# Late-round count folding moved from the vector engine to GpSimd, with register-held wait targets and new semaphores

A Trainium2 kernel in raw Bass, reviewed for correctness before it was run.

## The reference

~~~python
import numpy as np
import jax
import jax.numpy as jnp
def _softmax(x, axis=-1):
    return jax.nn.softmax(x, axis=axis)
def _gelu(x):
    return jax.nn.gelu(x, approximate=True)
def _silu(x):
    return jax.nn.silu(x)
def _sigmoid(x):
    return jax.nn.sigmoid(x)
def _layernorm(x, axis=-1, eps=1e-05):
    m = jnp.mean(x, axis=axis, keepdims=True)
    v = jnp.var(x, axis=axis, keepdims=True)
    return (x - m) / jnp.sqrt(v + eps)
def _scatter_add(tgt, idx, src, axis=0):
    return tgt.at[idx].add(src)
def _segment_sum(src, seg, n):
    return jax.ops.segment_sum(src, seg, n)
kernel_name = 'mk_adj_preln_d1_adj_r2_c5be2c'
def setup_inputs(seed: int=0):
    np.random.seed(seed)
    _w = jnp.asarray
    def _rec_inputs():
        import jax
        import jax.numpy as jnp
        _gk = jax.random.key(seed)
        x = -0.0005146 + 1 * jax.random.normal(jax.random.fold_in(_gk, 1), (8, 1024, 128), jnp.float32)
        _w = (1.0 + jnp.arange(1024, dtype=jnp.float32)) ** (-0.5)
        _w = _w / _w.mean()
        _pij = jnp.clip(0.015625 * _w[:, None] * _w[None, :], 0.0, 1.0)
        _a = jax.random.uniform(jax.random.fold_in(_gk, 2), (8, 1024, 1024)) < _pij
        adj = _a.astype(jnp.int32)
        return (x, adj)
    x, adj = _rec_inputs()
    def _L0_gnn_setup():
        import jax, jax.numpy as jnp
        import numpy as np
        B, N, C, OUT, S = (4, 1024, 128, 128, 25)
        DENSITY = 0.008
        key = jax.random.key(seed)
        kA, kX, kW = jax.random.split(key, 3)
        A = jax.random.bernoulli(kA, DENSITY, (B, N, N)).astype(jnp.int32)
        X = jax.random.normal(kX, (B, N, C), dtype=jnp.float32)
        W = jax.random.normal(kW, (2 * C, OUT), dtype=jnp.float32) * np.float32(1.0 / np.sqrt(2 * C))
        b = jnp.zeros((OUT,), dtype=jnp.float32)
        return {'A': A, 'X': X, 'W': W, 'b': b}
    _L0_gnn_all = _L0_gnn_setup()
    _L0_gnn_in = {k: v for k, v in _L0_gnn_all.items() if k in ('W', 'b')}
    del _L0_gnn_all
    return {'x': x, 'adj': adj, 'L0_gnn_W': _L0_gnn_in['W'], 'L0_gnn_b': _L0_gnn_in['b']}
def reference(x, adj, L0_gnn_W, L0_gnn_b):
    import jax
    import jax.numpy as jnp
    def _L0_gnn_ref(A, X, W, b):
        import jax, jax.numpy as jnp
        import numpy as np
        B, N, C, OUT, S = (4, 1024, 128, 128, 25)
        DENSITY = 0.008
        mask = A != 0
        neg_inf = jnp.float32(-jnp.inf)
        pri = -jnp.arange(N, dtype=jnp.float32)
        scores = jnp.where(mask, pri, neg_inf)
        vals, idx = jax.lax.top_k(scores, S)
        valid = vals > neg_inf
        feats = jax.vmap(lambda x, i: x[i])(X, idx)
        feats = jnp.where(valid[..., None], feats, neg_inf)
        agg = feats.max(axis=2)
        degree = mask.sum(axis=-1)
        agg = jnp.where((degree <= S)[..., None], jnp.maximum(agg, 0.0), agg)
        h = jnp.concatenate([X, agg], axis=-1)
        out = jax.nn.relu(jnp.einsum('bnf,fo->bno', h, W) + b)
        return out
    h = jnp.maximum(_layernorm(x, axis=-1), 0.0)
    x = x + _L0_gnn_ref(adj, h, L0_gnn_W, L0_gnn_b)
    return x
_drawn_inputs = setup_inputs
def setup_inputs(seed=0):
    import zlib
    import numpy as np
    out = dict(_drawn_inputs(seed))
    spreads = {'L0_gnn_b': (0.0, 0.1)}
    factors = {}
    for name, (base, spread) in spreads.items():
        noise = np.random.default_rng([zlib.crc32(name.encode()), seed]).standard_normal(out[name].shape)
        drawn = base * np.exp(spread * noise) if base else spread * noise
        out[name] = jnp.asarray(drawn.astype(out[name].dtype))
    for name, factor in factors.items():
        out[name] = (out[name] * factor).astype(out[name].dtype)
    return out
~~~

## The kernel before

This version passed the check below.

~~~python
from contextlib import ExitStack
import concourse.bass as bass
from concourse import mybir
F32 = mybir.dt.float32
F16 = mybir.dt.float16
BF16 = mybir.dt.bfloat16
I32 = mybir.dt.int32
ALU = mybir.AluOpType
ACT = mybir.ActivationFunctionType
AX = mybir.AxisListType
P = 128
NEIGHBOURS = 25
BASE = 4
EPS = 1e-5
SCALE = 4096.0
BIG = 128.0
def build(nc, x, adj, W, b, out):
    B, N, C = x.shape
    K = N // P
    ROWS = 512
    Q = ROWS // P
    GROUPS = B * N // ROWS
    PER_BATCH = N // ROWS
    UNROLL = 2 * PER_BATCH
    ITERS = GROUPS // UNROLL
    PAIRS = K // 2
    HALF = K // 2
    PART = P // 4
    USES = BASE * PAIRS
    READ = USES - 2
    def spread_over(first, last):
        return [[k for k in range(K) if use == first + k * (last - first + 1) // K] for use in range(USES)]
    LATE_WITH, PREFIX_WITH, RANK_WITH = spread_over(5, 8), spread_over(5, 12), spread_over(9, 13)
    LATE_HOT_USES, COUNT_USE, MASK_USES = (10, 11), 9, (4, 9)
    STATS_USES, MOMENTS_USE, SPREAD_USE, GAIN_USE = (4, 5), 6, 7, 8
    CHAINS, LINK = 4, 2
    SKEWS = 16 * (2 * CHAINS - 1)
    TURNS = K // 2
    FIRST_RING = 2 * TURNS + K
    RING = 2 * K + TURNS
    LATE_AT, RANK_AT, TURN_AT = 0, K, 2 * K
    assert C == P and K == 8 and PER_BATCH == 2 and BASE == 4
    assert RING % 2 == 0 and FIRST_RING % 2 == 0
    adj_v = adj.rearrange("b (h p q) j -> (b h) p (q j)", p=P, q=Q)
    xres_v = x.rearrange("b (h p q) c -> (b h) p (q c)", p=P, q=Q)
    out_v = out.rearrange("b (h p q) c -> (b h) p (q c)", p=P, q=Q)
    x_v = x.rearrange("b (p k) c -> b p (k c)", k=K)
    with ExitStack() as ctx:
        def sb(name, shape, dt):
            return ctx.enter_context(nc.sbuf_tensor(name, shape, dt))
        def psum(name, shape, dt):
            return ctx.enter_context(nc.psum_tensor(name, shape, dt))
        def sem(name):
            return ctx.enter_context(nc.semaphore(name))
        ones = sb("ones", [P, P], BF16)
        eye = sb("eye", [P, P], BF16)
        eye32 = sb("eye32", [P, P], F32)
        upto = sb("upto", [P, P], BF16)
        before = sb("before", [P, P], BF16)
        rank_w = sb("rank_w", [P, P], BF16)
        minus_w = sb("minus_w", [P, P], BF16)
        numbers = sb("numbers", [P, 32], F32)
        numbers_i = sb("numbers_i", [P, 32], I32)
        half_w = sb("half_w", [P, P], BF16)
        half_ones = sb("half_ones", [P, P], BF16)
        late_bias = sb("late_bias", [P, K], F32)
        late_bias_i = sb("late_bias_i", [P, K], I32)
        bias_late = sb("bias_late", [P, 1], F32)
        bias_cut = sb("bias_cut", [P, 1], F32)
        bias_big = sb("bias_big", [P, 1], F32)
        bias_eps = sb("bias_eps", [P, 1], F32)
        bias_in = sb("bias_in", [3, C], F32)
        bias_part = sb("bias_part", [3, 3, C], BF16)
        bias_rest = sb("bias_rest", [3, 2, C], F32)
        bias_sum = sb("bias_sum", [3, 3, C], BF16)
        bias_parts = sb("bias_parts", [3, Q * C], BF16)
        w_in = sb("w_in", [P, 2, C], F32)
        w_scaled = sb("w_scaled", [P, 2, C], F32)
        adj_in = sb("adj_in", [P, 2, Q * N], I32)
        mask = sb("mask", [P, Q, N], BF16)
        mask_t = sb("mask_t", [P, K, ROWS], BF16)
        past = sb("past", [P, K, ROWS], BF16)
        rank = sb("rank", [P, 2, K, ROWS], BF16)
        late = sb("late", [P, K, ROWS], BF16)
        late_skew = sb("late_skew", [P, K, ROWS], BF16)
        late_rank = sb("late_rank", [P, K, ROWS], BF16)
        late_most = sb("late_most", [P, 1], F32)
        late_other = sb("late_other", [1, CHAINS], F32)
        late_rounds = sb("late_rounds", [P, 2], I32)
        hot = sb("hot", [P, 3, K, ROWS], F16)
        late_hot = sb("late_hot", [P, K, ROWS], F16)
        x_in = sb("x_in", [P, K, C], F32)
        stats = sb("stats", [P, K, 6], F32)
        moments = sb("moments", [P, K, 2], F32)
        held = sb("held", [P, 4], F32)
        spread = sb("spread", [P, K], F32)
        gain = sb("gain", [P, K], F32)
        h32 = sb("h32", [P, K, C], F32)
        h_hi = sb("h_hi", [P, 2, K, C], F16)
        h_lo = sb("h_lo", [P, 2, K, C], F16)
        hi_skew = sb("hi_skew", [P, 2, K, C], F16)
        lo_skew = sb("lo_skew", [P, 2, K, C], F16)
        h_t = sb("h_t", [P, 2, PER_BATCH, Q, P], F32)
        best = sb("best", [P, 2, 2, 2, ROWS], F32)
        agg_t = sb("agg_t", [P, ROWS], F32)
        xres = sb("xres", [P, 2, Q * C], F32)
        picked = [psum(f"picked{s}", [P, 2, ROWS], F32) for s in range(2)]
        ring = [psum(f"ring{s}", [P, ROWS], F32) for s in range(2)]
        ring16 = [r[:, :].bitcast(BF16).rearrange("p (k r) -> p k r", k=2) for r in ring]
        side = psum("side", [P, ROWS], F32)
        final = psum("final", [P, ROWS], F32)
        adj_loaded = [sem(f"adj_loaded{s}") for s in range(2)]
        xres_loaded = [sem(f"xres_loaded{s}") for s in range(2)]
        stored = [sem(f"stored{s}") for s in range(2)]
        x_loaded = sem("x_loaded")
        weights_loaded = sem("weights_loaded")
        bias_step = sem("bias_step")
        basics_made = sem("basics_made")
        consts_made = sem("consts_made")
        mask_made = sem("mask_made")
        ring_written = sem("ring_written")
        prefix_written = sem("prefix_written")
        past_made = sem("past_made")
        ring_read = sem("ring_read")
        late_made = sem("late_made")
        late_skewed = sem("late_skewed")
        h_skewed = sem("h_skewed")
        count_written = sem("count_written")
        late_reduced = sem("late_reduced")
        rounds_known = sem("rounds_known")
        hot_made = sem("hot_made")
        picked_written = sem("picked_written")
        picked_copied = sem("picked_copied")
        picked_read = sem("picked_read")
        late_hot_made = [sem(f"late_hot_made{s}") for s in range(2)]
        late_written = [sem(f"late_written{s}") for s in range(2)]
        late_read = [sem(f"late_read{s}") for s in range(2)]
        fold_step = sem("fold_step")
        agg_made = sem("agg_made")
        final_written = sem("final_written")
        result_made = sem("result_made")
        stats_made = sem("stats_made")
        moments_made = sem("moments_made")
        spread_made = sem("spread_made")
        gain_made = sem("gain_made")
        centred = sem("centred")
        normed_made = sem("normed_made")
        h_made = sem("h_made")
        lo_made = sem("lo_made")
        h_written = sem("h_written")
        h_turned = sem("h_turned")
        block = ctx.enter_context(nc.Block())
        def over_groups(eng, step):
            with eng.Fori(0, ITERS - 1) as it:
                for u in range(UNROLL):
                    step(it, u)
            for u in range(UNROLL):
                step(ITERS - 1, u)
        def g_of(it, u):
            return it * UNROLL + u
        def batch_of(it, u):
            return it * (UNROLL // PER_BATCH) + u // PER_BATCH
        def at_end(it, u, ahead):
            return isinstance(it, int) and it * UNROLL + u + ahead >= GROUPS
        def ring_of(it, u):
            skipped = TURNS if at_end(it, u, 1) else 0
            return (it * UNROLL + u) * RING + FIRST_RING - skipped
        @block.sync
        def _(sp):
            def load_adj(g, slot):
                sp.dma_start(adj_in[:, slot, :], adj_v[g]).then_inc(adj_loaded[slot], 16)
            def load_xres(g, slot):
                sp.dma_start(xres[:, slot, :], xres_v[g]).then_inc(xres_loaded[slot], 16)
            def load_x(batch):
                sp.dma_start(x_in[:, :, :].rearrange("p k c -> p (k c)"), x_v[batch]).then_inc(x_loaded, 16)
            def skew(dst, src, signal):
                for r in range(CHAINS):
                    turn = LINK * r
                    sp.dma_start(dst[r::CHAINS, turn:K, :], src[r::CHAINS, 0:K - turn, :]).then_inc(signal, 16)
                    if r:
                        sp.dma_start(dst[r::CHAINS, 0:turn, :], src[r::CHAINS, K - turn:K, :]).then_inc(signal, 16)
            def skew_late(g):
                sp.wait_ge(late_made, PAIRS * (g + 1))
                skew(late_skew, late, late_skewed)
            def skew_h(batch, slot):
                sp.wait_ge(h_made, 2 * batch + 2)
                skew(hi_skew[:, slot], h_hi[:, slot], h_skewed)
                sp.wait_ge(lo_made, batch + 1)
                skew(lo_skew[:, slot], h_lo[:, slot], h_skewed)
            load_adj(0, 0)
            load_x(0)
            load_adj(1, 1)
            sp.dma_start(w_in[:, :, :], W.rearrange("(s p) n -> p s n", p=P)).then_inc(weights_loaded, 16)
            for i in range(3):
                sp.dma_start(bias_in[i:i + 1, :], b.rearrange("(a n) -> a n", a=1)).then_inc(weights_loaded, 16)
            load_xres(0, 0)
            for g in (0, 1):
                sp.wait_ge(mask_made, Q * (g + 1))
                load_adj(g + 2, g)
            skew_h(0, 0)
            skew_late(0)
            def step(it, u):
                g = g_of(it, u)
                if not at_end(it, u, 1):
                    sp.wait_ge(result_made, g + 1)
                    load_xres(g + 1, (u + 1) % 2)
                if u % PER_BATCH == 0 and not at_end(it, u, PER_BATCH):
                    sp.wait_ge(normed_made, batch_of(it, u) + 1)
                    load_x(batch_of(it, u) + 1)
                if not at_end(it, u, 1):
                    skew_late(g + 1)
                    if u % PER_BATCH == PER_BATCH - 1:
                        skew_h(batch_of(it, u + 1), ((u + 1) // PER_BATCH) % 2)
                sp.wait_ge(result_made, g + 2)
                sp.dma_start(out_v[g], xres[:, u % 2, :]).then_inc(stored[u % 2], 16)
                sp.wait_ge(stored[u % 2], 16 * (it * (UNROLL // 2) + u // 2 + 1))
                if not at_end(it, u, 4):
                    load_adj(g + 4, u % 2)
            over_groups(sp, step)
        @block.gpsimd
        def _(pool):
            nc.gpsimd.memset(ones[:, :], 1.0).then_inc(basics_made, 1)
            nc.gpsimd.memset(eye32[:, :], 1.0).then_inc(basics_made, 1)
            nc.gpsimd.iota(numbers_i[:, :], pattern=[[1, 32]], base=0, channel_multiplier=0).then_inc(basics_made, 1)
            nc.gpsimd.iota(late_bias_i[:, :], pattern=[[0, CHAINS], [P, LINK]], base=1, channel_multiplier=1).then_inc(basics_made, 1)
            nc.gpsimd.memset(half_ones[:, :], 0.5).then_inc(basics_made, 1)
            nc.gpsimd.memset(bias_cut[:, :], -float(NEIGHBOURS)).then_inc(basics_made, 1)
            nc.gpsimd.memset(bias_big[:, :], -BIG).then_inc(basics_made, 1)
            nc.gpsimd.memset(bias_eps[:, :], EPS).then_inc(basics_made, 1)
            nc.gpsimd.memset(bias_late[:, :], -(BASE + 0.5)).then_inc(basics_made, 1)
            pool.wait_ge(basics_made, 9)
            line = dict(pattern=[[1, P]], channel_multiplier=-1, fill=0.0)
            nc.gpsimd.affine_select(out=eye[:, :], in_=ones[:, :], compare_op=ALU.is_equal, base=0, **line).then_inc(basics_made, 1)
            nc.gpsimd.affine_select(out=upto[:, :], in_=ones[:, :], compare_op=ALU.is_ge, base=0, **line).then_inc(basics_made, 1)
            nc.gpsimd.affine_select(out=before[:, :], in_=ones[:, :], compare_op=ALU.is_gt, base=0, **line).then_inc(basics_made, 1)
            nc.gpsimd.affine_select(out=eye32[:, :], in_=eye32[:, :], compare_op=ALU.is_equal, base=0, **line).then_inc(basics_made, 1)
            def low_part(batch, slot):
                pool.wait_ge(h_made, 2 * batch + 2)
                nc.gpsimd.tensor_tensor(h_lo[:, slot, :, :], h32[:, :, :], h_hi[:, slot, :, :], ALU.subtract).then_inc(lo_made, 1)
            def normalize(batch):
                pool.wait_ge(gain_made, 2 * batch + 2)
                mean = moments[:, :, 0:1].to_broadcast([P, K, C])
                nc.gpsimd.tensor_tensor(h32[:, :, :], x_in[:, :, :], mean, ALU.subtract).then_inc(centred, 1)
                pool.wait_ge(centred, batch + 1)
                scale = gain[:, :].unsqueeze(2).to_broadcast([P, K, C])
                nc.gpsimd.tensor_tensor(h32[:, :, :], h32[:, :, :], scale, ALU.mult).then_inc(normed_made, 1)
            normalize(0)
            low_part(0, 0)
            def step(it, u):
                g = g_of(it, u)
                if not at_end(it, u, 1):
                    if u % PER_BATCH == PER_BATCH - 1:
                        normalize(batch_of(it, u + 1))
                        low_part(batch_of(it, u + 1), ((u + 1) // PER_BATCH) % 2)
            over_groups(pool, step)
        @block.scalar
        def _(act):
            act.wait_ge(basics_made, 10)
            def turned_mask(at, n):
                act.wait_ge(ring_written, at + n + 1)
                nc.scalar.activation(mask_t[:, 2 * n:2 * n + 2, :], ring16[n % 2], ACT.Abs).then_inc(ring_read, 1)
            def make_mask(q, slot, loaded, turned):
                act.wait_ge(adj_loaded[slot], loaded)
                act.wait_ge(ring_written, turned)
                nc.scalar.activation(mask[:, q, :], adj_in[:, slot, q * N:(q + 1) * N], ACT.Sign).then_inc(mask_made, 1)
            def stage(at, k, dst, bias):
                act.wait_ge(ring_written, at + k + 1)
                nc.scalar.activation(dst[:, k, :], ring[k % 2][:, :], ACT.Relu, bias=bias).then_inc(ring_read, 1)
            def find_past(g, k):
                act.wait_ge(prefix_written, g * K + k + 1)
                nc.scalar.activation(past[:, k, :], side[:, :], ACT.Relu, bias=bias_cut[:, 0:1]).then_inc(past_made, 1)
            def find_late(p, s, ranked):
                act.wait_ge(ring_read, ranked)
                nc.scalar.activation(late[:, 2 * p:2 * p + 2, :], rank[:, s, 2 * p:2 * p + 2, :], ACT.Sign,
                                     bias=bias_late[:, 0:1]).then_inc(late_made, 1)
            def spreads(batch):
                act.wait_ge(moments_made, K * batch + K)
                nc.scalar.activation(spread[:, :], moments[:, :, 1], ACT.Sqrt, bias=bias_eps[:, 0:1]).then_inc(spread_made, 1)
            def relu_parts(batch, slot):
                act.wait_ge(normed_made, batch + 1)
                nc.scalar.activation(h_hi[:, slot, :, :], h32[:, :, :], ACT.Relu).then_inc(h_made, 1)
                act.wait_ge(h_made, 2 * batch + 1)
                nc.scalar.activation(h32[:, :, :], h32[:, :, :], ACT.Relu).then_inc(h_made, 1)
            def turned_h(batch, slot):
                dst = h_t[:, slot, :, :, :].rearrange("c h q (a n) -> c n q h a", n=2)
                for n, bank in enumerate((side, final)):
                    act.wait_ge(h_written, 2 * batch + n + 1)
                    nc.scalar.copy(dst[:, n, :, :, :],
                                   bank[:, :].rearrange("c (q h a) -> c q h a", q=Q, h=PER_BATCH)).then_inc(h_turned, 1)
            def first_maxima(g, s, half):
                act.wait_ge(picked_written, g * USES + s + 1)
                nc.scalar.copy(best[:, half, s, :, :], picked[s][:, :, :]).then_inc(picked_copied, 1)
            for n in range(TURNS):
                turned_mask(0, n)
            spreads(0)
            relu_parts(0, 0)
            for k in range(K):
                find_past(0, k)
                if k:
                    stage(TURNS, k - 1, rank[:, 0], bias_big[:, 0:1])
            stage(TURNS, K - 1, rank[:, 0], bias_big[:, 0:1])
            turned_h(0, 0)
            find_late(0, 0, FIRST_RING - TURNS)
            act.wait_ge(consts_made, 5)
            for s in range(2):
                first_maxima(0, s, 0)
            for p in range(1, PAIRS):
                find_late(p, 0, FIRST_RING - TURNS)
            for n in range(TURNS):
                turned_mask(FIRST_RING - TURNS, n)
            def step(it, u):
                g = g_of(it, u)
                at = ring_of(it, u)
                more = not at_end(it, u, 1)
                new_batch = more and u % PER_BATCH == PER_BATCH - 1
                batch, slot = batch_of(it, u + 1), ((u + 1) // PER_BATCH) % 2
                for use in range(PAIRS, USES):
                    if use in MASK_USES and not at_end(it, u, 2):
                        make_mask(MASK_USES.index(use), u % 2, 16 * (it * (UNROLL // 2) + u // 2 + 2), at)
                    for k in LATE_WITH[use]:
                        stage(at + LATE_AT, k, late_rank, late_bias[:, k:k + 1])
                    for k in PREFIX_WITH[use] if more else []:
                        find_past(g + 1, k)
                    for k in RANK_WITH[use] if more else []:
                        stage(at + RANK_AT, k, rank[:, (u + 1) % 2], bias_big[:, 0:1])
                    if use == SPREAD_USE and new_batch:
                        spreads(batch)
                if new_batch:
                    relu_parts(batch, slot)
                if more:
                    for p in range(PAIRS):
                        find_late(p, (u + 1) % 2, at + RANK_AT + 2 * p + 2)
                if new_batch:
                    turned_h(batch, slot)
                if not at_end(it, u, 2):
                    for q in range(len(MASK_USES), Q):
                        make_mask(q, u % 2, 16 * (it * (UNROLL // 2) + u // 2 + 2), at)
                if more:
                    for s in range(2):
                        first_maxima(g + 1, s, (u + 1) % 2)
                if not at_end(it, u, 2):
                    for n in range(TURNS):
                        turned_mask(at + TURN_AT, n)
            over_groups(act, step)
        @block.tensor
        def _(pe):
            def take(at):
                if not isinstance(at, int) or at >= 2:
                    pe.wait_ge(ring_read, at - 1)
            def turn_mask(g, at, n):
                if n == 0:
                    pe.wait_ge(mask_made, Q * (g + 1))
                take(at + n)
                for j in range(2):
                    for q in range(Q):
                        last = nc.tensor.transpose(ring16[n % 2][:, j, q * P:(q + 1) * P], mask[:, q, 2 * n + j::K], eye[:, :])
                last.then_inc(ring_written, 1)
            def accumulate(at, k, terms):
                take(at + k)
                for i, (w, m) in enumerate(terms):
                    last = nc.tensor.matmul(ring[k % 2][:, :], w[:, :], m, start=(i == 0), stop=(i == len(terms) - 1))
                last.then_inc(ring_written, 1)
            def lower_sums(turned):
                for k in range(K):
                    if k % 2 == 0:
                        pe.wait_ge(ring_read, turned + k // 2 + 1)
                    nc.tensor.matmul(side[:, :], before[:, :], mask_t[:, k, :], start=(k == 0), stop=(k == K - 1))
            def prefix_sums(g, k):
                if k:
                    pe.wait_ge(past_made, g * K + k)
                nc.tensor.matmul(side[:, :], eye[:, :], mask_t[:, k, :], start=False, stop=True,
                                 skip_group_check=True).then_inc(prefix_written, 1)
            def ranks(g, at, k):
                pe.wait_ge(past_made, g * K + k + 1)
                accumulate(at, k, [(rank_w, mask_t[:, k, :]), (minus_w, past[:, k, :])])
            def late_ranks(g, at, k):
                if k == 0:
                    pe.wait_ge(late_skewed, SKEWS * (g + 1))
                terms = [(half_w, late_skew[:, k, :])]
                if k % LINK:
                    terms.append((half_ones, late_skew[:, k - 1, :]))
                accumulate(at, k, terms)
            def count(g):
                pe.wait_ge(result_made, g + 1)
                for i in range(LINK):
                    for c in range(CHAINS):
                        last = nc.tensor.matmul(final[c * PART:(c + 1) * PART, :], half_ones[:, 0:PART], late_skew[:, LINK * c + i, :],
                                                start=(i == 0), stop=(i == LINK - 1))
                last.then_inc(count_written, 1)
            def turn_h(batch, first):
                pe.wait_ge(h_made, 2 * batch + 2)
                for n, bank in enumerate((side, final)):
                    if n == 1 and not first:
                        pe.wait_ge(rounds_known, 2 * batch)
                    for j in range(4):
                        last = nc.tensor.transpose(bank[:, j * P:(j + 1) * P], h32[:, 4 * n + j, :], eye32[:, :])
                    last.then_inc(h_written, 1)
            def pick(dst, hi, lo, k, onehot, slot, start, stop):
                nc.tensor.matmul(dst, hi[:, slot, k, :], onehot, start=start, stop=False)
                return nc.tensor.matmul(dst, lo[:, slot, k, :], onehot, start=False, stop=stop)
            def pick_pair(g, use, slot):
                t, p = use // PAIRS, use % PAIRS
                if p == 0:
                    pe.wait_ge(hot_made, g * BASE + t + 1)
                if use in (2, 3):
                    pe.wait_ge(picked_copied, g * 2 + use - 1)
                if use > 3:
                    pe.wait_ge(picked_read, g * READ + use - 3)
                for j in range(2):
                    last = pick(picked[p % 2][:, j, :], h_hi, h_lo, 2 * p + j, hot[:, t % 3, 2 * p + j, :], slot, True, True)
                last.then_inc(picked_written, 1)
            def project(g, it, u, new_batch):
                slot = (u // PER_BATCH) % 2
                pe.wait_ge(result_made, g + 1)
                if u % PER_BATCH == 0:
                    pe.wait_ge(h_turned, 2 * batch_of(it, u) + 2)
                if new_batch:
                    pe.wait_ge(h_turned, 2 * batch_of(it, u + 1) + 2)
                part = u % PER_BATCH
                nc.tensor.matmul(final[:, :], ones[0:3, :], bias_parts[:, :], start=True, stop=False)
                for q in range(Q):
                    nc.tensor.matmul(final[:, q * C:(q + 1) * C], h_t[:, slot, part, q, :], w_scaled[:, 0, :],
                                     start=False, stop=False)
                pe.wait_ge(agg_made, g + 1)
                for q in range(Q):
                    last = nc.tensor.matmul(final[:, q * C:(q + 1) * C], agg_t[:, q * P:(q + 1) * P], w_scaled[:, 1, :],
                                            start=False, stop=(q == Q - 1))
                last.then_inc(final_written, 1)
            def late_round(g, done, r, slot):
                for s in range(2):
                    pe.wait_ge(picked_read, (g + 1) * READ - 1 + s)
                    pe.wait_ge(late_hot_made[s], done + r + 1)
                    pe.wait_ge(late_read[s], done + r + 1)
                    for j in range(2):
                        for i in range(LINK):
                            k = s * HALF + j * LINK + i
                            last = pick(picked[s][:, j, :], hi_skew, lo_skew, k, late_hot[:, k, :], slot, i == 0, i == LINK - 1)
                    last.then_inc(late_written[s], 1)
            rounds_done = pe.alloc_register("pe_rounds_done")
            pe.reg_mov(rounds_done, 0)
            pe.wait_ge(basics_made, 10)
            for n in range(TURNS):
                turn_mask(0, 0, n)
            pe.wait_ge(basics_made, 13)
            lower_sums(0)
            pe.wait_ge(consts_made, 5)
            for k in range(K):
                prefix_sums(0, k)
                if k:
                    ranks(0, TURNS, k - 1)
            ranks(0, TURNS, K - 1)
            turn_h(0, True)
            pe.wait_ge(lo_made, 1)
            for use in range(PAIRS):
                pick_pair(0, use, 0)
            for n in range(TURNS):
                turn_mask(1, FIRST_RING - TURNS, n)
            pe.wait_ge(h_turned, 2)
            pe.wait_ge(consts_made, 10)
            def step(it, u):
                g = g_of(it, u)
                at = ring_of(it, u)
                more = not at_end(it, u, 1)
                slot = (u // PER_BATCH) % 2
                next_slot = ((u + 1) // PER_BATCH) % 2
                new_batch = more and u % PER_BATCH == PER_BATCH - 1
                done = pe.snap(rounds_done)
                for use in range(PAIRS, USES):
                    if use == USES - 1 and u % PER_BATCH == 0:
                        pe.wait_ge(h_skewed, 2 * SKEWS * (batch_of(it, u) + 1))
                    pick_pair(g, use, slot)
                    if use == PAIRS and more:
                        lower_sums(at - TURNS)
                    for k in LATE_WITH[use]:
                        late_ranks(g, at + LATE_AT, k)
                    if K - 1 in LATE_WITH[use]:
                        count(g)
                    for k in PREFIX_WITH[use] if more else []:
                        prefix_sums(g + 1, k)
                    for k in RANK_WITH[use] if more else []:
                        ranks(g + 1, at + RANK_AT, k)
                if new_batch:
                    turn_h(batch_of(it, u + 1), False)
                pe.wait_ge(rounds_known, 1)
                pe.wait_ge(rounds_known, g + 1)
                n = pe.value_load(late_rounds[0:1, u % 2:u % 2 + 1], min_val=1, max_val=NEIGHBOURS)
                with pe.Fori(0, n) as r:
                    late_round(g, done, r, slot)
                pe.reg_add(rounds_done, rounds_done, n)
                done = pe.snap(rounds_done)
                late_round(g, done, 0, slot)
                pe.reg_add(rounds_done, rounds_done, 1)
                if more:
                    done = pe.snap(rounds_done)
                    if new_batch:
                        pe.wait_ge(lo_made, batch_of(it, u + 1) + 1)
                    for use in (0, 1):
                        pe.wait_ge(late_read[use], done + 1)
                        pick_pair(g + 1, use, next_slot)
                if not at_end(it, u, 2):
                    turn_mask(g + 2, at + TURN_AT, 0)
                if more:
                    pick_pair(g + 1, 2, next_slot)
                if not at_end(it, u, 2):
                    turn_mask(g + 2, at + TURN_AT, 1)
                if more:
                    pick_pair(g + 1, 3, next_slot)
                if not at_end(it, u, 2):
                    turn_mask(g + 2, at + TURN_AT, 2)
                    turn_mask(g + 2, at + TURN_AT, 3)
                project(g, it, u, new_batch)
            over_groups(pe, step)
        @block.vector
        def _(dve):
            def make_mask(q, slot, loaded, turned):
                dve.wait_ge(adj_loaded[slot], loaded)
                if turned is not None:
                    dve.wait_ge(ring_written, turned)
                nc.vector.tensor_scalar(mask[:, q, :], adj_in[:, slot, q * N:(q + 1) * N], 0.0, None,
                                        ALU.not_equal).then_inc(mask_made, 1)
            def stats_of(batch, classes):
                dve.wait_ge(x_loaded, 16 * batch + 16)
                for k in classes:
                    nc.vector.bn_stats(stats[:, k, :], x_in[:, k, :]).then_inc(stats_made, 1)
            def moments_of(batch):
                dve.wait_ge(stats_made, K * (batch + 1))
                nc.vector.memset(held[:, 3:4], 0.0)
                for k in range(K):
                    nc.vector.bn_aggr(moments[:, k, :], stats[:, k, :]).then_inc(moments_made, 1)
            def make_gain(batch):
                dve.wait_ge(spread_made, batch + 1)
                nc.vector.reciprocal(gain[:, :], spread[:, :]).then_inc(gain_made, 1)
                dve.wait_ge(gain_made, 2 * batch + 1)
                nc.vector.tensor_scalar(gain[:, :], gain[:, :], SCALE, None, ALU.mult).then_inc(gain_made, 1)
            def make_hot(t, s):
                nc.vector.tensor_scalar(hot[:, (t - 1) % 3, :, :], rank[:, s, :, :], float(t), None,
                                        ALU.is_equal).then_inc(hot_made, 1)
            def count_rounds(g, s):
                dve.wait_ge(count_written, g + 1)
                nc.vector.tensor_reduce(late_most[:, :], final[:, :], AX.X, ALU.max).then_inc(late_reduced, 1)
                dve.wait_ge(late_reduced, (CHAINS + 1) * g + 1)
                for c in range(CHAINS):
                    nc.vector.tensor_scalar(late_other[:, c:c + 1], late_most[c * PART:c * PART + 1, :], LINK * P / 2 - 1, 1.0, ALU.add,
                                            ALU.max).then_inc(late_reduced, 1)
                dve.wait_ge(late_reduced, (CHAINS + 1) * (g + 1))
                nc.vector.tensor_reduce(late_rounds[0:1, s:s + 1], late_other[:, :], AX.X, ALU.max).then_inc(rounds_known, 1)
            def take_pair(g, use, half):
                s = use % 2
                if use < PAIRS:
                    dve.wait_ge(picked_copied, 2 * g + s + 1)
                dve.wait_ge(picked_written, g * USES + use + 1)
                nc.vector.tensor_tensor(best[:, half, s, :, :], picked[s][:, :, :], best[:, half, s, :, :],
                                        ALU.max).then_inc(picked_read, 1)
            def take_late(s, i, done, r):
                dve.wait_ge(late_written[i], done + r + 1)
                nc.vector.tensor_tensor(best[:, s, i, :, :], picked[i][:, :, :], best[:, s, i, :, :],
                                        ALU.max).then_inc(late_read[i], 1)
            def make_late_hot(i, which):
                part = slice(i * HALF, (i + 1) * HALF)
                nc.vector.tensor_scalar(late_hot[:, part, :], late_rank[:, part, :], which, None,
                                        ALU.is_equal).then_inc(late_hot_made[i], 1)
            def finish_group(g, s, loaded):
                dve.wait_ge(final_written, g + 1)
                dve.wait_ge(xres_loaded[s], loaded)
                nc.vector.scalar_tensor_tensor(out=xres[:, s, :], in0=final[:, :], scalar=0.0, in1=xres[:, s, :],
                                               op0=ALU.max, op1=ALU.add).then_inc(result_made, 1)
            rounds_done = dve.alloc_register("dve_rounds_done")
            dve.reg_mov(rounds_done, 0)
            for i, opened in enumerate((result_made, late_read[0], late_read[1])):
                nc.vector.memset(held[:, i:i + 1], 0.0).then_inc(opened, 1)
            for q in range(Q):
                make_mask(q, 0, 16, None)
            stats_of(0, range(K))
            moments_of(0)
            dve.wait_ge(basics_made, 13)
            nc.vector.tensor_copy(numbers[:, :], numbers_i[:, :]).then_inc(consts_made, 1)
            nc.vector.scalar_tensor_tensor(out=rank_w[:, :], in0=eye[:, :], scalar=BIG, in1=upto[:, :], op0=ALU.mult,
                                           op1=ALU.add).then_inc(consts_made, 1)
            nc.vector.tensor_scalar(late_bias[:, :], late_bias_i[:, :], 0.5, -BIG / 2, ALU.mult, ALU.add).then_inc(consts_made, 1)
            dve.wait_ge(consts_made, 2)
            nc.vector.tensor_scalar(half_w[:, :], rank_w[:, :], 0.5, None, ALU.mult).then_inc(consts_made, 1)
            nc.vector.tensor_scalar(minus_w[:, :], eye[:, :], -BIG, None, ALU.mult).then_inc(consts_made, 1)
            make_gain(0)
            for q in range(Q):
                make_mask(q, 1, 16, TURNS)
            dve.wait_ge(ring_read, FIRST_RING - TURNS)
            make_hot(1, 0)
            make_hot(2, 0)
            dve.wait_ge(weights_loaded, 64)
            nc.vector.tensor_scalar(w_scaled[:, :, :], w_in[:, :, :], 1.0 / SCALE, None, ALU.mult).then_inc(consts_made, 1)
            rest = bias_in
            for i in range(3):
                nc.vector.tensor_copy(bias_part[:, i, :], rest[:, :]).then_inc(bias_step, 1)
                dve.wait_ge(bias_step, 2 * i + 1)
                if i < 2:
                    nc.vector.tensor_tensor(bias_rest[:, i, :], rest[:, :], bias_part[:, i, :], ALU.subtract).then_inc(bias_step, 1)
                    rest = bias_rest[:, i, :]
                    dve.wait_ge(bias_step, 2 * i + 2)
            nc.vector.tensor_scalar(bias_sum[:, 0, :], bias_part[:, 0, :], eye32[0:3, 0:1], None, ALU.mult).then_inc(bias_step, 1)
            for i in (1, 2):
                dve.wait_ge(bias_step, 5 + i)
                nc.vector.scalar_tensor_tensor(out=bias_sum[:, i, :], in0=bias_part[:, i, :], scalar=eye32[0:3, i:i + 1],
                                               in1=bias_sum[:, i - 1, :], op0=ALU.mult, op1=ALU.add).then_inc(bias_step, 1)
            dve.wait_ge(bias_step, 8)
            for q in range(Q):
                nc.vector.tensor_copy(bias_parts[:, q * C:(q + 1) * C], bias_sum[:, 2, :]).then_inc(consts_made, 1)
            take_pair(0, 2, 0)
            make_hot(3, 0)
            take_pair(0, 3, 0)
            def step(it, u):
                g, s = g_of(it, u), u % 2
                at = ring_of(it, u)
                more = not at_end(it, u, 1)
                new_batch = more and u % PER_BATCH == PER_BATCH - 1
                batch = batch_of(it, u + 1)
                for use in range(PAIRS, USES):
                    t, p = use // PAIRS, use % PAIRS
                    take_pair(g, use, s)
                    if use == 5:
                        make_hot(BASE, s)
                    if use == COUNT_USE:
                        count_rounds(g, s)
                    if use in LATE_HOT_USES:
                        dve.wait_ge(ring_read, at + RANK_AT)
                        make_late_hot(LATE_HOT_USES.index(use), numbers[:, 1:2])
                    if use in STATS_USES and new_batch:
                        half = STATS_USES.index(use)
                        stats_of(batch, range(half * HALF, (half + 1) * HALF))
                    if use == MOMENTS_USE and new_batch:
                        moments_of(batch)
                    if use == GAIN_USE and new_batch:
                        make_gain(batch)
                if more:
                    dve.wait_ge(ring_read, at + TURN_AT)
                    make_hot(1, 1 - s)
                done = dve.snap(rounds_done)
                dve.wait_ge(rounds_known, 1)
                dve.wait_ge(rounds_known, g + 1)
                n = dve.value_load(late_rounds[0:1, s:s + 1], min_val=1, max_val=NEIGHBOURS)
                with dve.Fori(0, n) as r:
                    for i in range(2):
                        take_late(s, i, done, r)
                        make_late_hot(i, numbers[:, bass.ds(r + 2, 1)])
                dve.reg_add(rounds_done, rounds_done, n)
                done = dve.snap(rounds_done)
                for i in range(2):
                    take_late(s, i, done, 0)
                dve.reg_add(rounds_done, rounds_done, 1)
                done = dve.snap(rounds_done)
                for i in range(2):
                    dve.wait_ge(late_read[i], done + 1)
                nc.vector.tensor_tensor(best[:, s, 0, :, :], best[:, s, 0, :, :], best[:, s, 1, :, :], ALU.max).then_inc(fold_step, 1)
                dve.wait_ge(fold_step, g + 1)
                nc.vector.tensor_tensor(agg_t[:, :], best[:, s, 0, 0, :], best[:, s, 0, 1, :], ALU.max).then_inc(agg_made, 1)
                if more:
                    make_hot(2, 1 - s)
                    take_pair(g + 1, 2, 1 - s)
                    make_hot(3, 1 - s)
                if more:
                    take_pair(g + 1, 3, 1 - s)
                finish_group(g, s, 16 * (it * (UNROLL // 2) + u // 2 + 1))
            over_groups(dve, step)
_INS = ["x", "adj", "L0_gnn_W", "L0_gnn_b"]
def kernel(**inputs):
    import numpy as _np
    import concourse.bacc as _bacc
    from concourse import mybir as _mybir
    from concourse.bass_utils import run_bass_kernel_spmd as _run
    nc = _bacc.Bacc("TRN2", target_bir_lowering=False, num_devices=1)
    arrays, args = {}, []
    for name in _INS:
        a = _np.ascontiguousarray(inputs[name])
        arrays[f"in_{name}_dram"] = a
        args.append(nc.dram_tensor(f"in_{name}_dram", a.shape, _mybir.dt.from_np(a.dtype), kind="ExternalInput").ap())
    shape = inputs["x"].shape
    args.append(nc.dram_tensor("out_0_dram", shape, _mybir.dt.float32, kind="ExternalOutput").ap())
    build(nc, *args)
    r = _run(nc, [arrays], core_ids=[0])
    return r.results[0]["out_0_dram"]
~~~

## The change

The vector engine keeps only the free-axis reduction of the PSUM count into `late_most`. GpSimd, which has idle time, takes over the small tail. It brings the four chain maxima onto partition 0, adjusts and clamps them, folds them with two `tensor_scalar` max instructions, and publishes the integer trip count in `late_rounds`. The new semaphores `late_folded` and `late_halved` order the GpSimd steps, and two running registers hold the wait targets. `low_part` is placed after the fold so that the trip count is ready early.

~~~diff
--- before.py
+++ after.py
@@ -85,8 +85,9 @@
         late_skew = sb("late_skew", [P, K, ROWS], BF16)
         late_rank = sb("late_rank", [P, K, ROWS], BF16)
         late_most = sb("late_most", [P, 1], F32)
         late_other = sb("late_other", [1, CHAINS], F32)
+        late_half = sb("late_half", [1, 1], F32)
         late_rounds = sb("late_rounds", [P, 2], I32)
         hot = sb("hot", [P, 3, K, ROWS], F16)
         late_hot = sb("late_hot", [P, K, ROWS], F16)
         x_in = sb("x_in", [P, K, C], F32)
@@ -126,8 +127,10 @@
         late_skewed = sem("late_skewed")
         h_skewed = sem("h_skewed")
         count_written = sem("count_written")
         late_reduced = sem("late_reduced")
+        late_folded = sem("late_folded")
+        late_halved = sem("late_halved")
         rounds_known = sem("rounds_known")
         hot_made = sem("hot_made")
         picked_written = sem("picked_written")
         picked_copied = sem("picked_copied")
@@ -245,13 +248,35 @@
                 scale = gain[:, :].unsqueeze(2).to_broadcast([P, K, C])
                 nc.gpsimd.tensor_tensor(h32[:, :, :], h32[:, :, :], scale, ALU.mult).then_inc(normed_made, 1)
             normalize(0)
             low_part(0, 0)
+            most_due = pool.alloc_register("pool_most_due")
+            others_due = pool.alloc_register("pool_others_due")
+            pool.reg_mov(most_due, 0)
+            pool.reg_mov(others_due, 0)
+            def fold_count(s):
+                pool.reg_add(most_due, most_due, 1)
+                pool.reg_add(others_due, others_due, CHAINS)
+                pool.wait_ge(late_reduced, 1)
+                pool.wait_ge(late_reduced, most_due)
+                for c in range(CHAINS):
+                    nc.gpsimd.tensor_scalar(late_other[:, c:c + 1], late_most[c * PART:c * PART + 1, :], LINK * P / 2 - 1, 1.0, ALU.add,
+                                            ALU.max).then_inc(late_folded, 1)
+                pool.wait_ge(late_folded, CHAINS)
+                pool.wait_ge(late_folded, others_due)
+                nc.gpsimd.tensor_scalar(late_half[:, :], late_other[:, 0:1], late_other[:, 1:2], late_other[:, 2:3], ALU.max,
+                                        ALU.max).then_inc(late_halved, 1)
+                pool.wait_ge(late_halved, 1)
+                pool.wait_ge(late_halved, most_due)
+                nc.gpsimd.tensor_scalar(late_rounds[0:1, s:s + 1], late_half[:, :], late_other[:, 3:4], None, ALU.max).then_inc(rounds_known, 1)
             def step(it, u):
                 g = g_of(it, u)
                 if not at_end(it, u, 1):
                     if u % PER_BATCH == PER_BATCH - 1:
                         normalize(batch_of(it, u + 1))
+                fold_count(u % 2)
+                if not at_end(it, u, 1):
+                    if u % PER_BATCH == PER_BATCH - 1:
                         low_part(batch_of(it, u + 1), ((u + 1) // PER_BATCH) % 2)
             over_groups(pool, step)
         @block.scalar
         def _(act):
@@ -534,17 +559,11 @@
                 nc.vector.tensor_scalar(gain[:, :], gain[:, :], SCALE, None, ALU.mult).then_inc(gain_made, 1)
             def make_hot(t, s):
                 nc.vector.tensor_scalar(hot[:, (t - 1) % 3, :, :], rank[:, s, :, :], float(t), None,
                                         ALU.is_equal).then_inc(hot_made, 1)
-            def count_rounds(g, s):
+            def count_rounds(g):
                 dve.wait_ge(count_written, g + 1)
                 nc.vector.tensor_reduce(late_most[:, :], final[:, :], AX.X, ALU.max).then_inc(late_reduced, 1)
-                dve.wait_ge(late_reduced, (CHAINS + 1) * g + 1)
-                for c in range(CHAINS):
-                    nc.vector.tensor_scalar(late_other[:, c:c + 1], late_most[c * PART:c * PART + 1, :], LINK * P / 2 - 1, 1.0, ALU.add,
-                                            ALU.max).then_inc(late_reduced, 1)
-                dve.wait_ge(late_reduced, (CHAINS + 1) * (g + 1))
-                nc.vector.tensor_reduce(late_rounds[0:1, s:s + 1], late_other[:, :], AX.X, ALU.max).then_inc(rounds_known, 1)
             def take_pair(g, use, half):
                 s = use % 2
                 if use < PAIRS:
                     dve.wait_ge(picked_copied, 2 * g + s + 1)
@@ -618,9 +637,9 @@
                     take_pair(g, use, s)
                     if use == 5:
                         make_hot(BASE, s)
                     if use == COUNT_USE:
-                        count_rounds(g, s)
+                        count_rounds(g)
                     if use in LATE_HOT_USES:
                         dve.wait_ge(ring_read, at + RANK_AT)
                         make_late_hot(LATE_HOT_USES.index(use), numbers[:, 1:2])
                     if use in STATS_USES and new_batch:
~~~

## The check

The check is the build for the chip, then a run in the instruction-level simulator with its race detector on. The run must end, and the outputs must be finite and agree with the reference within bounds. The ways it can end:

A. it passes
B. a data race: two accesses to the same memory (SBUF, PSUM or DRAM) that nothing orders, a PSUM bank conflict among them
C. a semaphore race: a wait that different increments can meet, or an increment or clear that is not ordered with a wait and can change what the wait sees
D. deadlock or hang: instructions wait on each other for ever, whether the build finds the cycle, the simulator stops, or the run times out
E. NaN or inf turns up in an output or on the way
F. wrong values: finite, but they differ from the reference by more than the check allows
G. a read of memory that was never written or still holds another tile's data, or an access out of bounds
H. the build refuses the kernel: no space, an operand or instruction that the hardware rules do not allow, or a check of the builder such as low-precision accumulation
I. the chip stops the program with an error

## The review, before the run

**Trip count and arithmetic.** `final` holds n_late − 128 per column, because `late` is ±1, weighted by 0.5 over 2·128 rows. `LINK * P / 2 - 1` is 127, so `late_other` is max(n_late − 1, 1), as before. `late_half` takes the max of columns 0, 1 and 2, and the last instruction adds column 3. All four chains are covered. The values are small integers, so the fp32-to-int32 write is exact.

**`late_most`.** The vector engine writes it and signals `late_reduced`, now once per group. GpSimd waits for `most_due` = g+1. The rewrite in step g+1 follows the vector engine's `dve.wait_ge(rounds_known, g + 1)` in step g. GpSimd raises that semaphore only after all four reads are complete through `late_folded`. Safe.

**`late_other`, `late_half`.** Each read after write on GpSimd has a semaphore: `late_folded` reaches 4(g+1), and `late_halved` reaches g+1. The next overwrite waits for `late_reduced` g+2, which lies behind `rounds_known` g+1 and so behind the last read. Safe.

**`late_rounds`.** Both `value_load` calls follow `rounds_known` ≥ g+1. The column is reused at g+2. By then PE has issued `count(g+2)` and the vector engine has reduced it, both after their loads for g. Safe.

**PSUM `final`.** `turn_h` writes it after `rounds_known` ≥ 2·batch. For g = 2·batch − 1 that value is g+1, which now arrives through `late_reduced` and GpSimd. The chain still starts at the completed `tensor_reduce`. `project` sits behind the same wait. No GpSimd instruction touches PSUM.

**Counts over the loop.** There are 16 groups: 3 loop trips of 4 steps, then 4 unrolled. `fold_count` runs in every step, the last included, and `count_rounds` matches it. The registers start at 0 and are advanced before use, so the final targets are 16 and 64. No old `(CHAINS + 1)` wait on `late_reduced` remains.

**Deadlock.** In an odd step GpSimd runs `normalize` first. It needs `make_gain` at use 8, before the count at use 9. PE's `turn_h` needs `h_made`, and so `normed_made`, which precedes the fold. `low_part` needs only `h_made` from the scalar engine, which never waits for `rounds_known`. PE waits for `lo_made` after its late rounds, and the sync engine waits for it in `skew_h`; neither feeds back into the fold. No cycle.

**Removed vector waits.** No other vector access relied on the old self-waits. The `best` chain is ordered through `picked_read` and `picked_written`, and `late_hot` through `late_written`.

**Space and operands.** `late_half` costs 4 bytes; the total is about 195 KB per partition against roughly 208 KiB usable. The two pointer scalars are both fp32 on partition 0, as is the input. Every cell read has been written.

**Least trusted place.** There are two doubts in `fold_count`.

First, `late_most[c * PART:c * PART + 1, :]` is read on partitions 32, 64 and 96 and written to partition 0, now on GpSimd. The Trainium skill, "GPSIMD Engine Reference", says core k owns partitions 16k to 16k+15. It also describes a Pool instruction reading partitions that another core wrote, so a shifted operand looks legal. A builder refusal remains possible.

Second, `pool.wait_ge(late_reduced, most_due)` passes a bare register where the other loops use `snap`. No expression is built from it, so the wait should read the current register. If a value were cached, `late_most` would be read too early.

Chances: A 0.77, B 0.06, C 0.02, D 0.03, E 0.005, F 0.015, G 0.01, H 0.08, I 0.01.

Forecast: A

## The result

The version failed with a data race.

~~~text
RaceCondition: Serialization hazard (Pool instruction with Q7 core 2 reading SBUF partitions 32-47 then Pool instruction with Q7 core 0 reading SBUF partitions 32-47): the earlier instruction is Pool instruction #29 and engine Pool is only synchronized with Pool instructions through #28 when the current instruction issues; two Q7 cores both reading, or both writing, the same 16 SBUF partitions at the same time can corrupt data and hang the Pool engine (seen on trn2 hardware). Make the Pool engine wait for the earlier instruction's completion before it issues the current one.
Earlier instruction:
I-391 :  PL TensorTensor wait:S[centred]>=R[Pool_tmp_388] out=[dt.float32@h32_set:[[1024, 128], [1, 1024]]] in=[dt.float32@h32_set:[[1024, 128], [1, 1024]], dt.float32@gain_set:[[8, 128], [1, 8], [0, 128]]] op=AluOpType.mult  update:S[normed_made]++1
Current instruction:
I-397 :  PL TensorScalarPtr out=[dt.float32@late_other_set+1:[[4, 1], [1, 1]]] in=[dt.float32@late_most_set+32:[[1, 1], [1, 1]], 127, 1] op0=AluOpType.add reverse0=False op1=AluOpType.max reverse1=False apply_transpose=False is_tensor_scalar_addr=False is_scalar_tensor_tensor=False is_tensor_tensor_scan=False negate_second_output=False  update:S[late_folded]++1
~~~

## The repair

A later version passed the same check. Against the failing version:

~~~diff
--- before.py
+++ after.py
@@ -270,12 +270,10 @@
                 nc.gpsimd.tensor_scalar(late_rounds[0:1, s:s + 1], late_half[:, :], late_other[:, 3:4], None, ALU.max).then_inc(rounds_known, 1)
             def step(it, u):
                 g = g_of(it, u)
+                fold_count(u % 2)
                 if not at_end(it, u, 1):
                     if u % PER_BATCH == PER_BATCH - 1:
                         normalize(batch_of(it, u + 1))
-                fold_count(u % 2)
-                if not at_end(it, u, 1):
-                    if u % PER_BATCH == PER_BATCH - 1:
                         low_part(batch_of(it, u + 1), ((u + 1) // PER_BATCH) % 2)
             over_groups(pool, step)
         @block.scalar
~~~

## Which parts matter

Each of these was run through the same check:

- only the part of the repair at lines 273 to 273 (from `if not at_end(it, u, 1):`) of the failing version: read memory that it had not written, or went out of bounds ("RuntimeError: Attempt to read data for sbuf tensor late_rounds (id: 41) accessed memory that's uninitialized")
- only the part of the repair at lines 276 to 278 (from `fold_count(u % 2)`) of the failing version: deadlocked ("DeadlockException: Deadlock detected! / simulate(): machine quiescent with 7 timeline(s) still parked — deadlock: /   core 0 I-1812: parked on SemWait { wait: SyncWait { sync_type: semaphore, id: 123, ant_name: Some("rounds_known"), wait_mode: sem_ge_imm, wait_value: Some(1), wait_reg: None }, receive_overhead_ns: 12 }")

## Why

**The fault.** The race is between two Pool instructions that share no bytes. In every odd step but the last the failing version runs `normalize(batch_of(it, u + 1))` and then `fold_count(u % 2)`. The last instruction of `normalize` is the multiply into `h32`, which is I-391 in the report. It covers 128 partitions, so Q7 core 2 reads `h32` and `gain` on its own partitions 32 to 47.

In `fold_count`, the loop reads `late_most[c * PART:c * PART + 1, :]` and writes `late_other[:, c:c + 1]` on partition 0. With `PART` = 32 and c = 1, the input is partition 32 and the output is column 1. That is I-397: `late_most_set+32` in, `late_other_set+1` out. The tool assigns this read to core 0, so core 0 reads partitions that belong to core 2. The c = 0 instruction reads and writes partition 0, so it does not leave core 0's partitions.

**Why nothing orders them.** The multiply raises `normed_made`. The scalar and sync engines wait on that semaphore, but Pool waits on nothing that follows from it before the fold.

- `pool.wait_ge(centred, batch + 1)` covers the subtract before the multiply. That agrees with "only synchronized with Pool instructions through #28" for a multiply numbered #29.
- `pool.wait_ge(late_reduced, most_due)` covers the vector reduction for group g. That reduction depends on `count(g)`, before which PE waits for `late_skewed`, `ring_read` and `result_made`, among others. None of these depends on the next batch's normalisation.

So core 2 may still be in the multiply when core 0 starts the c = 1 read. The detector rejects two cores reading the same 16 partitions when Pool has not waited for the earlier instruction. The reads at partitions 64 and 96 have the same shape, but the run stopped at its first report.

**The repair.** It moves `fold_count(u % 2)` ahead of `normalize`, and the two `if` blocks become one. The 128-partition Pool work before a fold now ends at the latest with an earlier step's `low_part`. PE waits for that through `pe.wait_ge(lo_made, batch_of(it, u + 1) + 1)`, or `pe.wait_ge(lo_made, 1)` at the start. Only later does it issue the `count` that leads to `late_reduced`. The fold's existing wait therefore covers all earlier `normalize` and `low_part` instructions.

On the other side, `pool.wait_ge(late_folded, others_due)` completes the shifted reads before `normalize` starts. This is a real ordering and does not merely silence the check. `low_part` came after the fold before and still does.

**The runs of parts.** The two parts are halves of one move, and neither works alone.

- Adding the early call alone gives two folds per step. Both folds of step 0 use column 0, and the second takes group 1's reduction. Column 1 is then unwritten when group 1 loads its count, which fits the uninitialised read of `late_rounds`.
- Removing the late call alone leaves no fold, so `rounds_known` is never raised. That fits the wait parked at value 1.

**Not settled.** A Pool wait on `normed_made` before the fold, with the order kept, should also serve (not run). The report does not show that the two reads overlapped in simulated time, only that nothing forbids it. The repair's effect on speed is not shown.

## On a chip

The tool message says that two Q7 cores reading the same 16 SBUF partitions at once can corrupt data and hang the Pool engine, and that this was seen on trn2 hardware. The Trainium skill's "GPSIMD Engine Reference" supports the missing order, since consecutive Pool instructions are no barrier between cores, but the stale read it describes is a read of freshly written data, not two reads. No run shown says whether the overlap would actually happen with this kernel's timing.

## The review in hindsight

The review reached the right line and asked the wrong question of it. It wrote that the Trainium skill "describes a Pool instruction reading partitions that another core wrote, so a shifted operand looks legal", and for that operand it named only a refusal by the builder as the risk. The passage it relied on is a warning about order between cores, and the review did not ask what the owning cores were doing at that moment.

It had also written "In an odd step GpSimd runs `normalize` first", but used that only to look for a deadlock. The statement "Each read after write on GpSimd has a semaphore" is true, yet it covers only dependencies through shared bytes.

The code held the answer. In an odd step with a next batch, the Pool compute instruction just before the fold is a 128-partition multiply that signals `normed_made`, and the fold's first waits are on `late_reduced`. Tracing `late_reduced` back through `count(g)` shows no link to that multiply. With c = 1 reading partition 32, core 0 enters core 2's partitions while core 2 may still be busy. The page did not state the hazard of two reads, so B could not be certain, but 0.06 was too low once the cross-core operand had been found.

## What to carry to other kernels

When small instructions move to GpSimd, list every operand that starts off partition 0. For each one, check that Pool has waited, directly or through other engines, or has drained, for every earlier Pool instruction in which a different Q7 core reads the same 16-partition group if this one reads it, or writes it if this one writes it, even if the tensors differ. Program order on Pool does not supply that wait. Check the instructions after the shifted access in the same way.
